# A change to a kernel

A Trainium2 kernel in raw Bass. Each change is traced through the code before it is run; then its result is given, and at the end why.

## The inputs

From the reference program:

~~~python
kernel_name = 'mk_seq_postln_d1_jaxref_r8_bc5ac0'
_drawn_inputs = setup_inputs
def setup_inputs(seed: int=0):
    np.random.seed(seed)
    _w = jnp.asarray
    def _L0_attn_setup():
        import jax, jax.numpy as jnp
        import numpy as np
        B, S, E, H = (2, 256, 512, 32)
        D = E // H
        ROPE_BASE = 10000.0
        MASK_VAL = -66504.0
        def _rope(x, cos, sin):
            x1, x2 = jnp.split(x, 2, axis=-1)
            return jnp.concatenate([x1 * cos - x2 * sin, x2 * cos + x1 * sin], axis=-1)
        key = jax.random.key(seed)
        k1, k2, k3, k4, k5 = jax.random.split(key, 5)
        return {'hidden_states': jax.random.normal(k1, (B, S, E), dtype=jnp.float32), 'qkv_w': jax.random.normal(k2, (E, 3 * E), dtype=jnp.float32) * 0.02, 'qkv_b': jax.random.normal(k3, (3 * E,), dtype=jnp.float32) * 0.02, 'out_w': jax.random.normal(k4, (E, E), dtype=jnp.float32) * 0.02, 'out_b': jax.random.normal(k5, (E,), dtype=jnp.float32) * 0.02}
    _L0_attn_in = _L0_attn_setup()
    def _L0_ffn_setup():
        import jax, jax.numpy as jnp
        import numpy as np
        NUM_EXPERTS = 8
        RANK = 32
        ALPHA = 16.0
        TOP_K = 2
        TEMPERATURE = 1.0
        GAMMA = 0.5
        SOFT_TOPK_TEMP = 0.5
        N_GRAM = 2
        EPS = 1e-06
        key = jax.random.key(seed)
        ks = jax.random.split(key, 6)
        d_in, d_out = (512, 512)
        Bsz, T = (4, 256)
        x = jax.random.normal(ks[0], (Bsz, T, d_in), dtype=jnp.float32)
        W = jax.random.normal(ks[1], (d_out, d_in), dtype=jnp.float32) / np.sqrt(d_in)
        b = jax.random.normal(ks[2], (d_out,), dtype=jnp.float32) * 0.01
        A = jax.random.normal(ks[3], (d_in, RANK), dtype=jnp.float32) / np.sqrt(d_in)
        Bmat = jax.random.normal(ks[4], (RANK, d_out), dtype=jnp.float32) * 0.01
        LiMEs = jax.random.normal(ks[5], (NUM_EXPERTS, RANK), dtype=jnp.float32) * 0.1
        return {'x': x, 'W': W, 'b': b, 'A': A, 'Bmat': Bmat, 'LiMEs': LiMEs}
    _L0_ffn_in = _L0_ffn_setup()
    _d = {'L0_attn_hidden_states': _L0_attn_in['hidden_states'], 'L0_attn_qkv_w': _L0_attn_in['qkv_w'], 'L0_attn_qkv_b': _L0_attn_in['qkv_b'], 'L0_attn_out_w': _L0_attn_in['out_w'], 'L0_attn_out_b': _L0_attn_in['out_b'], 'L0_ffn_W': _L0_ffn_in['W'], 'L0_ffn_b': _L0_ffn_in['b'], 'L0_ffn_A': _L0_ffn_in['A'], 'L0_ffn_Bmat': _L0_ffn_in['Bmat'], 'L0_ffn_LiMEs': _L0_ffn_in['LiMEs']}
    _x0 = _d['L0_attn_hidden_states']
    _d['L0_attn_hidden_states'] = jax.random.normal(jax.random.fold_in(jax.random.key(seed), 1), (2, 1024, 512), dtype=_x0.dtype)
    del _x0
    return _d
def setup_inputs(seed=0):
    import zlib
    import numpy as np
    out = dict(_drawn_inputs(seed))
    spreads = {}
    factors = {'L0_attn_qkv_w': 3.565,
     'L0_attn_qkv_b': 6.16,
     'L0_attn_out_w': 3.141,
     'L0_attn_out_b': 2.971,
     'L0_ffn_b': 8.0,
     'L0_ffn_A': 8.0,
     'L0_ffn_Bmat': 8.0,
     'L0_ffn_LiMEs': 8.0}
    for name, (base, spread) in spreads.items():
        noise = np.random.default_rng([zlib.crc32(name.encode()), seed]).standard_normal(out[name].shape)
        drawn = base * np.exp(spread * noise) if base else spread * noise
        out[name] = jnp.asarray(drawn.astype(out[name].dtype))
    for name, factor in factors.items():
        out[name] = (out[name] * factor).astype(out[name].dtype)
    return out
~~~

## The kernel

This version passes the check below. Parts that the changes do not touch are left out, as marked.

~~~python
import concourse.bass as bass
from concourse import mybir
from contextlib import ExitStack
F32, F32R, BF16 = mybir.dt.float32, mybir.dt.float32r, mybir.dt.bfloat16
ALU, ACT, AX = mybir.AluOpType, mybir.ActivationFunctionType, mybir.AxisListType
RMAX = bass.bass_isa.ReduceOp.max
P = 128
BATCH, SEQ, EMB, HEADS = 2, 1024, 512, 32
TOKENS = BATCH * SEQ
DIM = EMB // HEADS
HALF = DIM // 2
KT = EMB // P
HG = 4
GROUPS = BATCH * HEADS // HG
CHUNK = 512
PARTS = 3
# ... lines 17 to 20 left out
TILES = SEQ // P
RING = 3
# ... lines 23 to 25 left out
FFN = EMB + RANK
FH = FFN // 2
RC = 2 * P
RCHUNKS = TOKENS // RC
# ... lines 30 to 32 left out
LEAD = 7
# ... lines 34 to 43 left out
def load_q(sp, qk_scratch, g, q_dst, k_dst, loaded):
    qs, ks = qk_scratch
    for i, part in enumerate(Q_PARTS):
        src = qs[g, part, :, :].rearrange("o (r h) t -> (o r) h t", h=HG)
        sp.dma_start(q_dst[DIM * i:DIM * i + DIM, :, :], src).then_inc(loaded, 16)
    for lo, n in ((0, 3), (3, 2), (5, 1)):
        src = ks[g, 0:n, :, :].rearrange("o a (r h) t -> (o a r) h t", h=HG)
        sp.dma_start(k_dst[DIM * lo:DIM * (lo + n), :, :], src).then_inc(loaded, 16)
def load_chunk(sp, early, ctx_scratch, recip_scratch, b, ts, p):
    for blk in range(KT):
        src = ctx_scratch[bass.ds(b * 8 + 2 * blk, 2), :, :, ts]
        sp.dma_start(early.ctx_raw[p][:, blk, :], src.rearrange("o h d t -> (o h d) t")).then_inc(early.c_loaded[p], 16)
        src = recip_scratch[bass.ds(b * 8 + 2 * blk, 2), :, ts].rearrange("o h t -> (o h) t")
# ... lines 57 to 62 stand in the diff
        sem = lambda n: ctx.enter_context(nc.semaphore(n))
        self.wts = [(sb(f"{n}_hi", [P, KT, w], F32R), sb(f"{n}_lo", [P, KT, w], F32R)) for n, w in (("o", EMB), ("f", FFN))]
        self.w_raw = [sb("o_raw", [P, KT, EMB]), sb("f_raw", [P, KT, FFN])]
        chunks = [w[:, :, :].rearrange("p k e -> p (k e)")[:, 0:2 * KT * RC].rearrange("p (c k t) -> p c k t", c=2, k=KT)
# ... lines 67 to 72 stand in the diff
    ident, mask = consts
    xT, wqkv, bqk, bv, cos, sin2 = t["xT"], t["wqkv"], t["bqk"], t["bv"], t["cos"], t["sin2"]
    with ExitStack() as ctx:
        sb = lambda n, s, d=F32: ctx.enter_context(nc.sbuf_tensor(n, s, d))
        sem = lambda n: ctx.enter_context(nc.semaphore(n))
        w_raw = [first[0].bitcast(F32), first[1].bitcast(F32)]
        w_hi = sb("w_hi", [P, KT, 3 * EMB], F32R)
        w_lo = sb("w_lo", [P, KT, 3 * EMB], F32R)
        x_raw = sb("x_raw", [P, KT, CHUNK])
        x_hi = [sb(f"x_hi{i}", [P, KT, CHUNK], F32R) for i in range(2)]
        x_lo = [sb(f"x_lo{i}", [P, KT, CHUNK], F32R) for i in range(2)]
        cos_t = sb("cos_t", [P, SEQ])
        sin_t = sb("sin_t", [P, 2, SEQ])
        qk_bias = sb("qk_bias", [P, 8])
        v_bias = sb("v_bias", [P, EMB])
# ... lines 88 to 96 left out
        x_loaded, tables_loaded = sem("x_loaded"), sem("tables_loaded")
# ... lines 98 to 110 left out
        STORES = 2 * PARTS * 16
        X_TURN = 2
        PIECES = [(0, 256), (256, 512), (512, 1024), (1024, 1536)]
        PIECE_ORDER = [0, 1, 3, 2]
        def raw_piece(i):
            lo, hi = PIECES[i]
            return w_raw[lo // 512 % 2][:, :, lo % 512:lo % 512 + hi - lo]
        @block.sync
        def _(sp):
# ... lines 120 to 122 left out
            sp.dma_start(x_raw[:, 0:KT // 2, :], xT[:, 0:KT // 2, 0:CHUNK]).then_inc(x_head_loaded, 16)
            sp.dma_start(x_raw[:, KT // 2:, :], xT[:, KT // 2:, 0:CHUNK]).then_inc(x_loaded, 16)
# ... lines 125 to 132 left out
            with sp.Fori(0, BATCH) as b:
                for c in range(2):
# ... lines 135 to 139 left out
                    sp.dma_start(x_raw[:, :, :], xT[:, :, bass.ds(nxt, CHUNK)]).then_inc(x_loaded, 16)
# ... lines 141 to 149 left out
            for i in range(2):
                sp.wait_ge(stored[i], STORES * 4 + 1)
            sp.wait_ge(w_lo_done, 4)
            load_q(sp, qk_scratch, slice(0, 1), *first)
            for i in range(2):
                sp.wait_ge(stored[i], STORES * 4 * BATCH + 1)
            sp.wait_ge(x_loaded, 16 * 5)
        @block.scalar
        def _(act):
# ... lines 159 to 166 left out
            act.activation(x_hi[0][:, 0:KT // 2, :], x_raw[:, 0:KT // 2, :], ACT.Copy).then_inc(x_head_hi, 1)
            act.wait_ge(x_loaded, 16)
            act.activation(x_hi[0][:, KT // 2:, :], x_raw[:, KT // 2:, :], ACT.Copy).then_inc(x_hi_done, 1)
# ... lines 170 to 172 left out
            with act.Fori(0, BATCH) as b:
                for c in range(2):
                    for p in range(5):
# ... lines 176 to 187 left out
                        if p < 4:
                            act.wait_ge(rot_done, m + 1)
                            act.wait_ge(stored[p % 2], STORES * (4 * b + 2 * c + p // 2) + 1)
                            act.activation(parts[p % 2][:, 0], rotated[p % 2][:, :, :], ACT.Copy).then_inc(hi_done, 1)
                        if p == X_TURN:
                            act.wait_ge(x_loaded, 16 * (2 * b + c) + 32)
                            act.activation(x_hi[1 - c][:, :, :], x_raw[:, :, :], ACT.Copy).then_inc(x_hi_done, 1)
        @block.vector
        def _(dve):
            dve.sem_inc(v_free, 2)
            dve.sem_inc(ab_free, 2)
            def split_w(n):
                lo, hi = PIECES[PIECE_ORDER[n]]
                dve.wait_ge(w_hi_done, n + 1)
                dve.tensor_tensor(w_lo[:, :, lo:hi], raw_piece(PIECE_ORDER[n]), w_hi[:, :, lo:hi].bitcast(F32),
                                  ALU.subtract).then_inc(w_lo_done, 1)
            split_w(0)
            for wait, ks in ((x_head_hi, slice(0, KT // 2)), (x_hi_done, slice(KT // 2, KT))):
# ... lines 206 to 211 left out
            with dve.Fori(0, BATCH) as b:
                for c in range(2):
                    for p in range(5):
# ... lines 215 to 235 left out
                        if p < 4:
                            dve.wait_ge(v_done, m + 1)
                            dst = v_all[:, bass.ds(8 * b, 8), 4 * c + p, :]
# ... lines 239 to 245 left out
        def _(pool):
            pool.memset(ident[:, :], 0.0).then_inc(const_set, 1)
            pool.wait_ge(const_set, 1)
            pool.affine_select(out=ident[:, :], in_=ident[:, :], compare_op=ALU.not_equal, fill=1.0, base=0,
# ... lines 250 to 255 left out
            with pool.Fori(0, BATCH) as b:
# ... lines 257 to 267 left out
        def _(pe):
            with pe.Fori(0, BATCH) as b:
                for c in range(2):
                    pe.wait_ge(x_hi_done, 2 * b + c + 1)
                    terms = ((x_hi[c], w_hi), (x_lo[c], w_hi), (x_hi[c], w_lo))
                    for p in range(4):
# ... lines 274 to 276 left out
                        for half in range(2):
                            w0 = P * (2 * p + half)
                            for i, (xs, ws) in enumerate(terms):
                                if p == 0 and half == 0 and i == 1:
                                    pe.wait_ge(x_lo_done, 2 * b + c + 1)
                                for k in range(KT):
                                    last = pe.matmul(pair_ps[p % 2][:, half, :], ws[:, k, w0:w0 + P], xs[:, k, :],
                                                     start=(i + k == 0), stop=(i == 2 and k == KT - 1))
# ... lines 285 to 287 left out
                        for i, (xs, ws) in enumerate(terms):
                            for k in range(KT):
                                last = pe.matmul(v_ps[p % 2][:, :], xs[:, k, P * p:P * p + P], ws[:, k, 2 * EMB:3 * EMB],
                                                 start=(i + k == 0), stop=(i == 2 and k == KT - 1))
                        last.then_inc(v_done, 1)
def attention_block(nc, t, qk_scratch, v_all, ctx_scratch, sum_scratch, recip_scratch, first, consts, early):
    with ExitStack() as ctx:
        sb = lambda n, s, d=F32: ctx.enter_context(nc.sbuf_tensor(n, s, d))
        sem = lambda n: ctx.enter_context(nc.semaphore(n))
        NR = ROWS + PARTS
        ident, mask = consts
        q_sb = [first[0]] + [sb(f"q_sb{i}", [P, HG, SEQ], BF16) for i in range(1, RING)]
# ... lines 300 to 306 stand in the diff
        neg = sb("neg", [32, P])
        neg_rest = sb("neg_rest", [32, P])
        m_parts = [sb(f"m_parts{i}", [32, PARTS, P], BF16) for i in range(RING)]
        wts, w_raw = early.wts, early.w_raw
        st_ps = [ctx.enter_context(nc.psum_tensor(f"st_ps{i}", [P, 512], F32)) for i in range(3)]
        mx_ps = [ctx.enter_context(nc.psum_tensor(f"mx_ps{i}", [P, 512], F32)) for i in range(3)]
# ... lines 313 to 319 stand in the diff
        v_staged, evac_done, const_done = sem("v_staged"), sem("evac_done"), sem("const_done")
        dve_gate, pool_gate = sem("dve_gate"), sem("pool_gate")
# ... lines 322 to 328 stand in the diff
                body(g, g % RING, g // RING, lambda d, g=g: 0 <= g + d < GROUPS)
            with eng.Fori(0, (G1 - G0) // RING) as it:
                for g in range(G0, G0 + RING):
                    body(RING * it + g, g % RING, it + g // RING, lambda d: True)
            for g in range(G1, last):
                body(g, g % RING, g // RING, lambda d, g=g: 0 <= g + d < GROUPS)
        def turn(r, k, d):
            return k + ((r + d) // RING + 1)
        def mx_unit(g, s, h, extra=0):
            if isinstance(g, int) and g == -2:
                return 4 * (s - (NS - LEAD)) + h
            first = 4 * LEAD
            return (4 * NS + 1) * (g + 1) + (first + 4 * s + h + (1 if s >= M_STEP else 0) + extra)
# ... lines 342 to 351 left out
        def _(sp):
            def body(g, r, k, on):
                if on(2) and not (isinstance(g, int) and g == -2):
                    if on(-1):
                        sp.wait_ge(st_done, 4 * NS * g)
                    slot = (r + 2) % RING
                    load_q(sp, qk_scratch, span(g + 2), q_sb[slot], k_sb[slot], loaded[slot])
# ... lines 359 to 361 left out
                if on(-1):
                    slot = (r - 1) % RING
                    sp.wait_ge(evac_done, 2 * g)
                    for h in range(HG):
                        sp.dma_start(ctx_scratch[span(g - 1), h, :, :].rearrange("o d t -> (o d) t"),
                                     ctx_sb[slot][32 * h:32 * h + DIM, :]).then_inc(ctx_stored[slot], 16)
                    sp.dma_start(sum_scratch[span(g - 1), :, :].rearrange("o h t -> (o h) t"),
                                 ctx_sb[slot][DIM:P:32, :]).then_inc(ctx_stored[slot], 16)
                if on(1):
                    slot = (r + 1) % RING
                    sp.wait_ge(m_split, g + 2)
                    for part in range(PARTS):
                        sp.dma_start(q_sb[slot][ROWS + part:ROWS + part + 1, :, :].rearrange("o h (i q) -> o (h i) q", q=P),
                                     m_parts[slot][:, part, :]).then_inc(m_row[slot], 16)
                if isinstance(g, int) and g == GROUPS - 2:
                    for slot in range(RING):
                        sp.wait_ge(ctx_stored[slot], STORES * len(range(slot, GROUPS // BATCH, RING)) + 1)
                    sp.dma_start(early.sums[:, 0, :], by_batch(sum_scratch)[:, 0, :]).then_inc(early.sums_in, 16)
                if isinstance(g, int) and g == GROUPS - 1:
                    sp.wait_ge(early.recip_done, 1)
                    sp.dma_start(by_batch(recip_scratch)[:, 0, :], early.recips[:, 0, :]).then_inc(early.recip_out, 16)
                    sp.wait_ge(early.recip_out, 16)
                    sp.wait_ge(fw_lo, 2)
# ... lines 385 to 392 stand in the diff
                pool.memset(k_sb[i][ROWS:ROWS + PARTS, :, :], 1.0).then_inc(const_done, 1)
                pool.wait_ge(const_done, 2 * i + 1)
                pool.memset(v_sb[i][:, :, :, DIM:32], 1.0).then_inc(const_done, 1)
                pool.wait_ge(const_done, 2 * i + 2)
            for i, (hi, lo) in enumerate(wts):
                pool.wait_ge(fw_hi, i + 1)
                pool.tensor_tensor(lo[:, :, :], w_raw[i][:, :, :], hi[:, :, :].bitcast(F32), ALU.subtract)\
                    .then_inc(fw_lo, 1)
            def body(g, r, k, on):
                for s in range(NS):
                    if s == 0 and on(1):
                        if on(-1):
                            pool.wait_ge(st_done, 4 * NS * (g - 1) + (4 * LAG + 1))
                        src = v_all[:, span(g + 1), :, :].rearrange("p o j (h d) -> p (o j) h d", h=HG)
                        pool.sem_inc(pool_gate, 1)
                        pool.tensor_copy(v_sb[(r + 1) % RING][:, :, :, 0:DIM], src).then_inc(v_staged, 1)
# ... lines 409 to 415 left out
                    if s == M_STEP + 1 and on(1):
                        slot = (r + 1) % RING
# ... lines 418 to 421 left out
                        pool.tensor_copy(m_parts[slot][:, 0, :], neg[:, :]).then_inc(m_rest, 1)
                        pool.wait_ge(m_rest, 3 * g + 4)
                        pool.tensor_tensor(neg_rest[:, :], neg[:, :], m_parts[slot][:, 0, :], ALU.subtract).then_inc(m_rest, 1)
                        pool.wait_ge(m_rest, 3 * g + 5)
                        pool.sem_inc(pool_gate, 1)
                        pool.tensor_copy(m_parts[slot][:, 1, :], neg_rest[:, :]).then_inc(m_rest, 1)
                        pool.wait_ge(m_rest, 3 * g + 6)
                        pool.tensor_tensor(m_parts[slot][:, 2, :], neg_rest[:, :], m_parts[slot][:, 1, :],
                                           ALU.subtract).then_inc(m_split, 1)
            turns(pool, body, -1, GROUPS)
        @block.scalar
        def _(act):
            for i in range(RING):
                act.sem_inc(ctx_stored[i], 1)
            act.wait_ge(fw_loaded, 32)
            for i, (hi, lo) in enumerate(wts):
                act.activation(hi[:, :, :], w_raw[i][:, :, :], ACT.Copy).then_inc(fw_hi, 1)
            def body(g, r, k, on):
                for s in range(NS):
                    if s == LAG and on(-1):
                        act.wait_ge(pv_done, NS * g)
                        act.activation(ctx_sb[(r - 1) % RING][:, 512:], o_ps[:, 1, :], ACT.Copy).then_inc(evac_done, 1)
                    if s == NS - 1 and on(0):
                        act.wait_ge(pv_done, NS * g + (LAST_0 + 1))
                        if not (isinstance(g, int) and g < RING):
                            act.wait_ge(ctx_stored[r], STORES * k + 1)
                        act.activation(ctx_sb[r][:, 0:512], o_ps[:, 0, :], ACT.Copy).then_inc(evac_done, 1)
                    if on(0):
                        lo, hi = q_range(s)
                        w = hi - lo
# ... lines 452 to 457 left out
            turns(act, body, -1, GROUPS + 1)
        @block.vector
        def _(dve):
            def body(g, r, k, on):
                for s in range(NS):
# ... lines 463 to 468 left out
                    if s == NS - LEAD and on(1):
                        dve.wait_ge(max_done, mx_unit(g, s - 1, HG - 1) + 1)
                        a = mx_a[(r + 1) % RING][:, :, TILES // 2:TILES]
# ... lines 472 to 478 left out
                    for h in range(HG):
                        dve.wait_ge(mx_done, mx_unit(g, s, h) + 1)
                        bank = mx_bank(g, r, s, h)
                        slot = (r + d) % RING
                        dst = mx_a[slot][:, h, i:i + 1] if half == 0 else mx_b[:, h, i - 4:i - 3]
# ... lines 484 to 490 left out
            turns(dve, body, -2, GROUPS - 1)
            dve.wait_ge(early.sums_in, 16)
            dve.reciprocal(early.recips[:, 0, :], early.sums[:, 0, :]).then_inc(early.recip_done, 1)
        @block.tensor
        def _(pe):
            def score(g, r, s, h):
                j, half = STEPS[s]
                lo, hi = q_range(s)
# ... lines 499 to 501 left out
                pe.matmul(bank[:, 0:hi - lo], k_sb[r][0:NR, h, P * j:P * j + P], q_sb[r][0:NR, h, lo:hi],
                          start=True, stop=True).then_inc(st_done, 1)
            def maxima(slot, unit, bank, ms, h):
                i, half = MSTEPS[ms]
                lo, hi = 512 * half, min(P * (i + 1), 512 * (half + 1))
                if not (isinstance(unit, int) and unit < 3):
                    pe.wait_ge(max_done, unit - 2)
                pe.matmul(mx_ps[bank][:, 0:hi - lo], q_sb[slot][0:ROWS, h, P * i:P * i + P],
                          k_sb[slot][0:ROWS, h, lo:hi], start=True, stop=True).then_inc(mx_done, 1)
            def values(g, r, s):
                j, half = STEPS[s]
                lo, hi = q_range(s)
# ... lines 514 to 521 left out
                for h in range(HG):
                    last = pe.matmul(o_ps[32 * h:32 * h + 32, half, lo - 512 * half:hi - 512 * half],
                                     v_sb[r][:, j, h, :], probs[s % PRING][:, h, 0:hi - lo],
                                     start=(j == 0), stop=(j == (3 if half == 0 else 7)))
                last.then_inc(pv_done, 1)
            def body(g, r, k, on):
                for s in range(NS):
                    d, ms = (1, s + LEAD) if s < NS - LEAD else (2, s + LEAD - NS)
                    if s == 0 and isinstance(g, int) and g == 0:
                        pe.wait_ge(const_done, 2 * RING)
                    if s == 0 and on(0):
                        pe.wait_ge(m_row[r], 16 * PARTS * turn(r, k, 0))
                    if ms == 0 and on(d):
                        pe.wait_ge(loaded[(r + d) % RING], LOADS * turn(r, k, d))
                    if s == M_STEP and on(1):
                        unit, bank = m_unit(g, r, on)
                        pe.wait_ge(comb_done, g + 2)
                        pe.wait_ge(max_done, unit - 2)
                        pe.transpose(mx_ps[bank][0:32, 0:P], mx_a[(r + 1) % RING][:, :, :].rearrange("p h i -> p (h i)"),
                                     ident[:, :]).then_inc(mx_done, 1)
                    for h in range(HG):
                        if on(0):
                            score(g, r, s, h)
                        if on(d):
                            maxima((r + d) % RING, mx_unit(g, s, h), mx_bank(g, r, s, h), ms, h)
                    if s >= LAG and on(0):
                        values(g, r, s - LAG)
                    if s < LAG and on(-1):
                        values(g - 1, (r - 1) % RING, s - LAG + NS)
            turns(pe, body, -2, GROUPS + 1)
def ffn_block(nc, t, v_all, ctx_scratch, sum_scratch, recip_scratch, ident, early, out):
    (o_hi, o_lo), (f_hi, f_lo) = early.wts
    ctx_raw, recip_b, c_loaded = early.ctx_raw, early.recip_b, early.c_loaded
    with ExitStack() as ctx:
        sb = lambda n, s, d=F32: ctx.enter_context(nc.sbuf_tensor(n, s, d))
        sem = lambda n: ctx.enter_context(nc.semaphore(n))
        two = lambda n, s, d=F32: [sb(f"{n}{i}", s, d) for i in range(2)]
        x_rows, x_bias = two("x_rows", [P, 2, EMB]), two("x_bias", [P, 2, EMB])
        ctx_n = sb("ctx_n", [P, KT, 2, P])
        ctx_hi, ctx_lo = two("ctx_hi", [P, KT, 2, P], F32R), two("ctx_lo", [P, KT, 2, P], F32R)
        y_sb, n1 = two("y_sb", [P, 2, EMB]), two("n1", [P, 2, EMB])
        n1_bias = two("n1_bias", [P, 2, EMB])
        nt_hi, nt_lo = two("nt_hi", [P, KT, P], F32R), two("nt_lo", [P, KT, P], F32R)
        res = v_all[:, :, :, :].rearrange("p g j f -> p (g j f)").rearrange("p (c a e) -> p c a e", c=RCHUNKS, a=2)
        z_sb = sb("z_sb", [P, RCHUNKS, 2, RANK])
        h_sl = sb("h_sl", [P, RCHUNKS, EXPERTS])
        o_bias, f_bias = sb("o_bias", [P, EMB]), sb("f_bias", [P, EMB])
# ... lines 569 to 575 stand in the diff
        lm_diag = sb("lm_diag", [RCHUNKS * EXPERTS, RCHUNKS * RANK])
        weight_t = sb("weight_t", [RCHUNKS * EXPERTS, P])
        route = lambda n: sb(n, [P, RCHUNKS, EXPERTS])
        d_sl, logits, prob, top, gate, weight = map(route, ("d_sl", "logits", "prob", "top", "gate", "weight"))
        stat = sb("stat", [P, RCHUNKS])
        peak, peak_all, coef = sb("peak", [P, 2]), sb("peak_all", [P, 2]), sb("coef", [P, 2])
        zp = sb("zp", [P, RCHUNKS * 2, RANK])
        zp_parts = sb("zp_parts", [P, RCHUNKS * 2, 3, RANK], F32R)
        zpt = sb("zpt", [3 * RANK, 2 * RCHUNKS, P], F32R)
        a_ps = [ctx.enter_context(nc.psum_tensor(f"a_ps{i}", [P, 512], F32)) for i in range(2)]
# ... lines 586 to 588 left out
        cn_done, ch_done, cl_done = sem("cn_done"), sem("ch_done"), sem("cl_done")
        a_done, y_done, bn_done, mv_done = sem("a_done"), sem("y_done"), sem("bn_done"), sem("mv_done")
        std_done, rstd_done, shift_done, n1_done = sem("std_done"), sem("rstd_done"), sem("shift_done"), sem("n1_done")
        xb_done, nb_done = sem("xb_done"), sem("nb_done")
        t_done, nh_done, nl_done = sem("t_done"), sem("nh_done"), sem("nl_done")
        f_done, r_done = sem("f_done"), sem("r_done")
        chain, peak_done, reduced = sem("chain"), sem("peak_done"), sem("reduced")
        e_in, e_out = sem("e_in"), sem("e_out")
        diag_zero, diag_in = sem("diag_zero"), sem("diag_in")
        w_ready = sem("w_ready")
        wt_done, wt_copied, mix_done = sem("wt_done"), sem("wt_copied"), sem("mix_done")
        zh_done, zp_ready, zt_done, zpt_done = sem("zh_done"), sem("zp_ready"), sem("zt_done"), sem("zpt_done")
        b_hi, b_ready = sem("b_hi"), sem("b_ready")
# ... lines 602 to 608 stand in the diff
                body(c, c % 2, c // 2, lambda d, c=c: 0 <= c + d < RCHUNKS)
            with eng.Fori(0, (T1 - T0) // 2) as it:
                for c in (T0, T0 + 1):
                    body(2 * it + c, c % 2, it + c // 2, lambda d: True)
            for c in range(T1, RCHUNKS + 1):
                body(c, c % 2, c // 2, lambda d, c=c: 0 <= c + d < RCHUNKS)
        span = lambda c, n=1: slice(c, c + n) if isinstance(c, int) else bass.ds(c, n)
        def d_bank(i):
            return a_ps[i][:, :] if i < 2 else f_ps[i - 2][:, 0, :]
        @block.sync
# ... lines 619 to 625 stand in the diff
                    sp.wait_ge(cn_done, c + 1)
                    sp.wait_ge(xb_done, c + 1)
                    lo = 2 * RC * v + RC * p
                    ts = slice(lo, lo + RC) if isinstance(v, int) else bass.ds(lo, RC)
                    load_chunk(sp, early, ctx_scratch, recip_scratch, b, ts, p)
                    load_x(c, p)
            load_x(0, 0)
            sp.dma_start(o_bias[:, :], t["bo"].partition_broadcast(P)).then_inc(biases_in, 16)
            sp.dma_start(f_bias[:, :], t["bf"].partition_broadcast(P)).then_inc(biases_in, 16)
# ... lines 635 to 640 stand in the diff
            sp.dma_start(by_batch(recip_scratch)[:, 1, :], early.recips[:, 1, :]).then_inc(early.recip_out, 16)
            for i in range(3):
                sp.dma_start(b_raw[RANK * i:RANK * i + RANK, :], t["bmat"]).then_inc(consts_in, 16)
            sp.wait_ge(early.recip_out, 32)
            with sp.Fori(0, RCHUNKS // BATCH // 2) as v:
                load(1, v)
            sp.wait_ge(diag_zero, 1)
            for c in range(RCHUNKS):
                sp.dma_start(lm_diag[EXPERTS * c:EXPERTS * (c + 1), RANK * c:RANK * (c + 1)],
                             t["limes"].rearrange("(e r) -> e r", e=EXPERTS)).then_inc(diag_in, 16)
            with sp.Fori(0, RCHUNKS // 2) as it:
                for p in range(2):
                    sp.wait_ge(n1_done, 4 * it + (2 * RCHUNKS + 2 * p + 2))
                    sp.dma_start(out[bass.ds(2 * it + p, 1), :, :].rearrange("o p (a e) -> (o p) a e", a=2), n1[p][:, :, :])\
                        .then_inc(out_stored[p], 16)
            for p in range(2):
                sp.wait_ge(out_stored[p], 16 * RCHUNKS // 2 + 1)
        @block.gpsimd
        def _(pool):
            pool.sem_inc(xb_done, 2)
            pool.memset(lm_diag[:, :], 0.0).then_inc(diag_zero, 1)
            pool.wait_ge(biases_in, 48)
# ... lines 663 to 669 stand in the diff
                        ins = pool.tensor_tensor(x_bias[q][:, a, :], x_rows[q][:, a, :], o_bias[:, :], ALU.add)
                    ins.then_inc(xb_done, 1)
                if on(0):
                    pool.wait_ge(n1_done, 2 * c + 2)
                    pool.wait_ge(r_done, 9 * c + 6)
                    for a in range(2):
                        ins = pool.tensor_tensor(n1_bias[p][:, a, :], n1[p][:, a, :], f_bias[:, :], ALU.add)
                    ins.then_inc(nb_done, 1)
            turns(pool, body)
# ... lines 679 to 681 left out
        def _(act):
            for i in range(2):
                act.sem_inc(out_stored[i], 1)
            def normalise(c, p, rows):
                act.wait_ge(mv_done, 2 * c + 2)
                act.wait_ge(eps_set, 1)
                act.activation(std[:, :], mv[:, :, 1], ACT.Sqrt, bias=eps[:, 0:1]).then_inc(std_done, 1)
                act.wait_ge(shift_done, c + 1)
# ... lines 690 to 692 left out
            def body(c, p, k, on):
                if on(-1):
                    for a in range(2):
                        act.wait_ge(t_done, 2 * c + (a - 1))
                        act.activation(nt_hi[a][:, :, :], t_ps[a][:, :].rearrange("p (k q) -> p k q", k=KT), ACT.Copy)\
                            .then_inc(nh_done, 1)
                if on(1):
                    act.wait_ge(cn_done, c + 4)
                    act.activation(ctx_hi[1 - p][:, :, :, :], ctx_n[:, :, :, :], ACT.Copy).then_inc(ch_done, 1)
                if on(0):
                    normalise(c, p, lambda a: y_sb[p][:, a, :])
            turns(act, body)
            act.wait_ge(consts_in, 48)
            act.activation(b_parts[:, :], b_raw[:, :], ACT.Copy).then_inc(b_hi, 1)
            act.wait_ge(e_in, 1)
# ... lines 708 to 713 stand in the diff
            for i in range(RCHUNKS // 2):
                act.wait_ge(zt_done, i + 1)
                act.activation(zpt[:, 4 * i:4 * i + 4, :], t_ps[i % 2][0:3 * RANK, :].rearrange("p (j q) -> p j q", j=4),
                               ACT.Copy).then_inc(zpt_done, 1)
            with act.Fori(0, RCHUNKS // 2) as it:
                for p in range(2):
                    act.wait_ge(out_stored[p], 16 * it + 1)
                    normalise(2 * it + (RCHUNKS + p), p, lambda a: d_bank(2 * p + a))
        @block.vector
        def _(dve):
            links = [0]
            def link(ins):
                links[0] += 1
                ins.then_inc(chain, 1)
                dve.wait_ge(chain, links[0])
# ... lines 729 to 739 stand in the diff
                dve.scalar_tensor_tensor(out=shift[:, :], in0=mv[:, :, 0], scalar=-1.0, in1=rstd[:, :], op0=ALU.mult,
                                         op1=ALU.mult).then_inc(shift_done, 1)
            def body(c, p, k, on):
                if on(-1):
                    for a in range(2):
                        dve.wait_ge(nh_done, 2 * c + (a - 1))
                        dve.tensor_tensor(nt_lo[a][:, :, :], t_ps[a][:, :].rearrange("p (k q) -> p k q", k=KT),
                                          nt_hi[a][:, :, :].bitcast(F32), ALU.subtract).then_inc(nl_done, 1)
                if on(1):
                    q = 1 - p
                    dve.wait_ge(c_loaded[q], CL * (k + ((p + 1) // 2 + 1)))
                    if on(0):
                        dve.wait_ge(cl_done, c + 1)
# ... lines 753 to 756 left out
                    if isinstance(c, int) and c == 0:
                        dve.wait_ge(early.sums_in, 32)
                        dve.reciprocal(early.recips[:, 1, :], early.sums[:, 1, :]).then_inc(early.recip_done, 1)
                    dve.wait_ge(ch_done, c + 2)
                    dve.tensor_tensor(ctx_lo[q][:, :, :, :], ctx_n[:, :, :, :], ctx_hi[q][:, :, :, :].bitcast(F32),
                                      ALU.subtract).then_inc(cl_done, 1)
                if on(0):
                    dve.wait_ge(xb_done, c + 3)
                    for a in range(2):
                        dve.wait_ge(a_done, 2 * c + (a + 1))
# ... lines 767 to 773 stand in the diff
                                      ALU.subtract).then_inc(b_ready, 1)
                if on(-1):
                    q = 1 - p
                    dve.wait_ge(nb_done, c)
                    for a in range(2):
                        dve.wait_ge(f_done, 2 * c + (a - 1))
                        o = res[:, span(c - 1), a, :].rearrange("p o e -> p (o e)")
                        dve.tensor_tensor(o[:, 0:FH], f_ps[a][:, 0, 0:FH], n1_bias[q][:, a, 0:FH], ALU.add).then_inc(r_done, 1)
                        dve.tensor_tensor(o[:, FH:EMB], f_ps[a][:, 1, 0:EMB - FH], n1_bias[q][:, a, FH:EMB],
                                          ALU.add).then_inc(r_done, 1)
                        dve.tensor_copy(z_sb[:, span(c - 1), a, :].rearrange("p o e -> p (o e)"),
                                        f_ps[a][:, 1, EMB - FH:FH]).then_inc(r_done, 1)
# ... lines 786 to 788 left out
                    dve.tensor_tensor(z_lm[:, :, :], f_ps[1][:, 1, EMB - FH:FH].unsqueeze(1).to_broadcast([P, EXPERTS, RANK]),
# ... lines 790 to 823 left out
                .then_inc(w_ready, 1)
            dve.wait_ge(wt_done, 1)
            dve.tensor_copy(weight_t[:, :], t_ps[0][0:RCHUNKS * EXPERTS, 0:P]).then_inc(wt_copied, 1)
            dve.wait_ge(mix_done, 1)
            mix = t_ps[1][:, 0:RCHUNKS * RANK].rearrange("p (c r) -> p c r", c=RCHUNKS)
            for a in range(2):
                ins = dve.scalar_tensor_tensor(out=zp[:, a::2, :], in0=z_sb[:, :, a, :], scalar=SCALING, in1=mix,
                                               op0=ALU.mult, op1=ALU.mult)
            ins.then_inc(e_in, 1)
            dve.wait_ge(e_in, 3)
# ... lines 834 to 845 stand in the diff
                for i, (lhs, rhs) in enumerate(terms):
                    for k in range(KT):
# ... lines 848 to 854 stand in the diff
                        pe.wait_ge(n1_done, 2 * c + (a - 1))
                        for kk in range(KT):
# ... lines 857 to 867 stand in the diff
                        pe.wait_ge(r_done, 9 * c + (5 * a + 3))
                        hi = lambda kk: nt_hi[a][:, kk, :]
                        lo = lambda kk: nt_lo[a][:, kk, :]
                        for half in range(2):
                            last = split_product(f_ps[a][:, half, 0:FH], ((hi, f_hi), (lo, f_hi), (hi, f_lo)), FH, FH * half)
                        last.then_inc(f_done, 1)
            turns(pe, body)
            def rows(n):
                if n >= 4:
                    pe.wait_ge(n1_done, 2 * RCHUNKS + n - 3)
                pe.matmul(d_bank(n % 4), ident[:, :], res[:, n // 2, n % 2, :], start=True, stop=False)
            def gated(n):
                pe.wait_ge(zpt_done, n // 4 + 1)
                pe.matmul(d_bank(n % 4), zpt[:, n, :], b_parts[:, :], start=False, stop=True).then_inc(d_done, 1)
# ... lines 882 to 885 left out
            pe.transpose(t_ps[0][0:RCHUNKS * EXPERTS, 0:P], weight[:, :, :].rearrange("p c e -> p (c e)"), ident[:, :])\
# ... lines 887 to 893 left out
            for i in range(RCHUNKS // 2):
                if i >= 2:
                    pe.wait_ge(zpt_done, i - 1)
                for j in range(4):
                    last = pe.transpose(t_ps[i % 2][0:3 * RANK, P * j:P * j + P],
                                        zp_parts[:, 4 * i + j, :, :].rearrange("p i r -> p (i r)").bitcast(F32), ident[:, :])
# ... lines 900 to 906 left out
def build(nc, t, out):
    with ExitStack() as ctx:
        dram = lambda n, s, d: nc.dram_tensor(n, s, d, kind="Internal").ap()
        qk_scratch = [dram(f"{n}_scratch", [GROUPS, PARTS, DIM * HG, SEQ], BF16) for n in "qk"]
        ctx_scratch = dram("ctx_scratch", [GROUPS, HG, DIM, SEQ], F32)
        sum_scratch = dram("sum_scratch", [GROUPS, HG, SEQ], F32)
        recip_scratch = dram("recip_scratch", [GROUPS, HG, SEQ], F32)
        sb = lambda c, n, s, d: c.enter_context(nc.sbuf_tensor(n, s, d))
        with ExitStack() as early:
            v_all = sb(early, "v_all", [P, GROUPS, TILES, HG * DIM], F32)
            consts = sb(early, "ident", [P, P], F32), sb(early, "mask", [P, 512], F32)
            first = [sb(early, f"{n}_sb0", [P, HG, SEQ], BF16) for n in "qk"] + [early.enter_context(nc.semaphore("loaded0"))]
            project_block(nc, t, qk_scratch, v_all, first, consts)
            prepared = Early(nc, early)
            attention_block(nc, t, qk_scratch, v_all, ctx_scratch, sum_scratch, recip_scratch, first, consts, prepared)
            ffn_block(nc, t, v_all, ctx_scratch, sum_scratch, recip_scratch, consts[0], prepared, out)
def kernel(L0_attn_hidden_states, L0_attn_qkv_w, L0_attn_qkv_b, L0_attn_out_w, L0_attn_out_b, L0_ffn_W, L0_ffn_b,
           L0_ffn_A, L0_ffn_Bmat, L0_ffn_LiMEs):
    import numpy as np
    import concourse.bacc as bacc
    from concourse.bass_utils import run_bass_kernel_spmd
    c = np.ascontiguousarray
    x = np.asarray(L0_attn_hidden_states).reshape(TOKENS, EMB)
    rows = lambda w: c(np.asarray(w).reshape(KT, P, -1).transpose(1, 0, 2))
    def pairs(w):
        w = np.asarray(w).reshape(-1, 3, 2, 4, HG, 2, HALF)
        qk = w[:, 0:2].transpose(0, 1, 2, 5, 3, 6, 4).reshape(len(w), 2 * EMB)
        return qk, w[:, 2].reshape(len(w), EMB)
# ... lines 935 to 937 left out
    ang = np.arange(SEQ, dtype=np.float32)[None, :] * inv_freq[np.arange(P) % 32 // HG][:, None]
    cos, sin = np.cos(ang).astype(np.float32), np.sin(ang).astype(np.float32)
    arrays = {
        "xT": rows(x.T), "x": c(x.reshape(RCHUNKS, P, 2 * EMB)),
# ... lines 942 to 949 left out
    out = nc.dram_tensor("out", (RCHUNKS, P, 2 * EMB), F32, kind="ExternalOutput").ap()
    build(nc, t, out)
    r = run_bass_kernel_spmd(nc, [arrays], core_ids=[0])
    return r.results[0]["out"].reshape(BATCH, SEQ, EMB)
~~~

## The check

Each version is built for the chip and then run in the instruction-level simulator with its race detector on. The run must end, and the outputs must be finite and agree with the reference within bounds. A version can fail by a data race, a semaphore race, a deadlock, NaN or inf, wrong values, a read of memory that it has not written, or a refusal by the build. The simulator fills memory that was never written with NaN and refuses most reads of bytes that still belong to an earlier tile.

## Change 1, to the kernel above

~~~diff
--- before.py
+++ after.py
@@ -57,6 +57,7 @@
         sp.dma_start(early.recip_b[p][:, blk, :], src.unsqueeze(1).to_broadcast([8, DIM, RC])).then_inc(early.c_loaded[p], 16)
 def by_batch(scratch):
     return scratch.rearrange("(b g) h t -> b (g h t)", b=BATCH).rearrange("b (p f) -> p b f", p=P)
+CTX_STORES = 5 * 16
 class Early:
     def __init__(self, nc, ctx):
         sb = lambda n, s, d=F32: ctx.enter_context(nc.sbuf_tensor(n, s, d))
@@ -67,6 +68,8 @@
                   for w in self.w_raw]
         self.ctx_raw, self.recip_b = ([c[:, i] for i in range(2)] for c in chunks)
         self.sums, self.recips = sb("sums", [P, BATCH, SEQ * HEADS // P]), sb("recips", [P, BATCH, SEQ * HEADS // P])
+        self.ctx_sb = [sb(f"ctx_sb{i}", [P, SEQ]) for i in range(RING)]
+        self.ctx_stored = [sem(f"ctx_stored{i}") for i in range(RING)]
         self.c_loaded = [sem(f"c_loaded{i}") for i in range(2)]
         self.sums_in, self.recip_done, self.recip_out = sem("sums_in"), sem("recip_done"), sem("recip_out")
 def project_block(nc, t, qk_scratch, v_all, first, consts):
@@ -300,7 +303,7 @@
         k_sb = [first[1]] + [sb(f"k_sb{i}", [P, HG, SEQ], BF16) for i in range(1, RING)]
         v_sb = [sb(f"v_sb{i}", [P, TILES, HG, 32]) for i in range(RING)]
         probs = [sb(f"probs{i}", [P, HG, 512]) for i in range(PRING)]
-        ctx_sb = [sb(f"ctx_sb{i}", [P, SEQ]) for i in range(RING)]
+        ctx_sb, ctx_stored = early.ctx_sb, early.ctx_stored
         scratch = [sb(f"scratch{i}", [P, 512], BF16) for i in range(3)]
         mx_a = [sb(f"mx_a{i}", [P, HG, TILES]) for i in range(RING)]
         mx_b = sb("mx_b", [P, HG, TILES // 2])
@@ -313,7 +316,6 @@
         o_ps = ctx.enter_context(nc.psum_tensor("o_ps", [P, 2, 512], F32))
         loaded = [first[2]] + [sem(f"loaded{i}") for i in range(1, RING)]
         m_row = [sem(f"m_row{i}") for i in range(RING)]
-        ctx_stored = [sem(f"ctx_stored{i}") for i in range(RING)]
         st_done, exp_done, mask_done, pv_done = sem("st_done"), sem("exp_done"), sem("mask_done"), sem("pv_done")
         mx_done, max_done, comb_done = sem("mx_done"), sem("max_done"), sem("comb_done")
         m_split, m_rest = sem("m_split"), sem("m_rest")
@@ -322,7 +324,7 @@
         fw_loaded, fw_hi, fw_lo = sem("fw_loaded"), sem("fw_hi"), sem("fw_lo")
         block = ctx.enter_context(nc.Block())
         LOADS = 9 * 16
-        STORES = 5 * 16
+        STORES = CTX_STORES
         G0, G1 = 1, 13
         def turns(eng, body, first, last):
             for g in range(first, G0):
@@ -385,8 +387,6 @@
                     for p in range(2):
                         load_chunk(sp, early, ctx_scratch, recip_scratch, 0, slice(RC * p, RC * p + RC), p)
             turns(sp, body, -2, GROUPS + 1)
-            for slot in range(RING):
-                sp.wait_ge(ctx_stored[slot], STORES * len(range(slot, GROUPS, RING)) + 1)
         @block.gpsimd
         def _(pool):
             for i in range(RING):
@@ -569,7 +569,7 @@
         lm = sb("lm", [P, EXPERTS, RANK])
         b_raw = sb("b_raw", [3 * RANK, EMB])
         b_parts = sb("b_parts", [3 * RANK, EMB], F32R)
-        eps = sb("eps", [P, 1])
+        eps, root_eps = sb("eps", [P, 1]), sb("root_eps", [P, 1])
         bn, mv = sb("bn", [P, 2, 6]), sb("mv", [P, 2, 2])
         std, rstd, shift = sb("std", [P, 2]), sb("rstd", [P, 2]), sb("shift", [P, 2])
         z_lm = sb("z_lm", [P, EXPERTS, RANK])
@@ -602,7 +602,8 @@
         d_done, dve_gate = sem("d_done"), sem("dve_gate3")
         out_stored = [sem(f"out_stored{i}") for i in range(2)]
         block = ctx.enter_context(nc.Block())
-        CL = (2 * KT + 1) * 16
+        x_loaded = [sem(f"x_rows_in{i}") for i in range(2)]
+        CL = 2 * KT * 16
         T0, T1 = 1, RCHUNKS - 1
         def turns(eng, body):
             for c in range(-1, T0):
@@ -619,7 +620,7 @@
         def _(sp):
             def load_x(c, p):
                 sp.dma_start(x_rows[p][:, :, :], t["x"][span(c), :, :].rearrange("o p (a e) -> (o p) a e", a=2))\
-                    .then_inc(c_loaded[p], 16)
+                    .then_inc(x_loaded[p], 16)
             def load(b, v):
                 for p in range(2):
                     c = RCHUNKS // BATCH * b + 2 * v + p
@@ -635,6 +636,8 @@
             sp.dma_start(lm[:, :, :], t["limes"].partition_broadcast(P).rearrange("p (e r) -> p e r", e=EXPERTS))\
                 .then_inc(biases_in, 16)
             load_x(1, 1)
+            for slot in range(RING):
+                sp.wait_ge(early.ctx_stored[slot], CTX_STORES * len(range(slot, GROUPS, RING)) + 1)
             sp.dma_start(early.sums[:, 1, :], by_batch(sum_scratch)[:, 1, :]).then_inc(early.sums_in, 16)
             load(0, 1)
             sp.wait_ge(early.recip_done, 2)
@@ -663,7 +666,7 @@
             def body(c, p, k, on):
                 if on(1):
                     q = 1 - p
-                    pool.wait_ge(c_loaded[q], CL * (k + ((p + 1) // 2 + 1)))
+                    pool.wait_ge(x_loaded[q], 16 * (k + ((p + 1) // 2 + 1)))
                     if on(-1):
                         pool.wait_ge(y_done, 2 * c)
                     for a in range(2):
@@ -708,6 +711,7 @@
             act.activation(prob[:, :, :], logits[:, :, :], ACT.Exp, scale=GAMMA).then_inc(e_out, 1)
             act.wait_ge(e_in, 2)
             act.activation(gate[:, :, :], logits[:, :, :], ACT.Exp, scale=-2.0).then_inc(e_out, 1)
+            act.activation(root_eps[:, :], eps[:, :], ACT.Sqrt)
             act.wait_ge(e_in, 3)
             for i in (0, 2):
                 act.activation(zp_parts[:, :, i, :], zp[:, :, :], ACT.Copy).then_inc(zh_done, 1)
@@ -729,11 +733,12 @@
             dve.sem_inc(cn_done, 2)
             dve.sem_inc(r_done, 18)
             dve.memset(eps[:, :], LN_EPS).then_inc(eps_set, 1)
-            def statistics(c):
+            def aggregate(c):
                 for a in range(2):
                     dve.wait_ge(bn_done, 2 * c + (a + 1))
                     dve.sem_inc(dve_gate, 1)
                     dve.bn_aggr(mv[:, a, :], bn[:, a, :]).then_inc(mv_done, 1)
+            def scales(c):
                 dve.wait_ge(std_done, c + 1)
                 dve.reciprocal(rstd[:, :], std[:, :]).then_inc(rstd_done, 1)
                 dve.wait_ge(rstd_done, c + 1)
@@ -767,7 +772,8 @@
                         dve.tensor_tensor(y_sb[p][:, a, :], a_ps[a][:, :], x_bias[p][:, a, :], ALU.add).then_inc(y_done, 1)
                         dve.wait_ge(y_done, 2 * c + (a + 1))
                         dve.bn_stats(bn[:, a, :], y_sb[p][:, a, :]).then_inc(bn_done, 1)
-                    statistics(c)
+                    aggregate(c)
+                    scales(c)
                 if isinstance(c, int) and c == RCHUNKS:
                     dve.wait_ge(b_hi, 1)
                     dve.tensor_tensor(b_parts[2 * RANK:, :], b_raw[2 * RANK:, :], b_parts[2 * RANK:, :].bitcast(F32),
@@ -834,12 +840,22 @@
             dve.wait_ge(zh_done, 1)
             dve.tensor_tensor(zp_parts[:, :, 1, :], zp[:, :, :], zp_parts[:, :, 0, :].bitcast(F32), ALU.subtract)\
                 .then_inc(zp_ready, 1)
-            with dve.Fori(0, RCHUNKS // 2) as it:
+            def tile_stats(n, i, a):
+                dve.wait_ge(d_done, n + 1)
+                dve.bn_stats(bn[:, a, :], d_bank(i)).then_inc(bn_done, 1)
+            def second_norm(c, p, ahead):
+                tile_stats(2 * c + 1, 2 * p + 1, 1)
+                aggregate(RCHUNKS + c)
+                if ahead:
+                    dve.wait_ge(mv_done, 2 * c + (2 * RCHUNKS + 1))
+                    tile_stats(2 * c + 2, (2 * p + 2) % 4, 0)
+                scales(RCHUNKS + c)
+            tile_stats(0, 0, 0)
+            with dve.Fori(0, RCHUNKS // 2 - 1) as it:
                 for p in range(2):
-                    for a in range(2):
-                        dve.wait_ge(d_done, 4 * it + (2 * p + a + 1))
-                        dve.bn_stats(bn[:, a, :], d_bank(2 * p + a)).then_inc(bn_done, 1)
-                    statistics(2 * it + (RCHUNKS + p))
+                    second_norm(2 * it + p, p, True)
+            for p in range(2):
+                second_norm(RCHUNKS - 2 + p, p, p == 0)
         @block.tensor
         def _(pe):
             def split_product(dst, terms, width=EMB, col=0):
@@ -848,7 +864,16 @@
                         last = pe.matmul(dst, lhs(k), rhs[:, k, col:col + width], start=(i + k == 0),
                                          stop=(i == 2 and k == KT - 1))
                 return last
+            def project(c, p, a):
+                hi = lambda kk: ctx_hi[p][:, kk, a, :]
+                lo = lambda kk: ctx_lo[p][:, kk, a, :]
+                split_product(a_ps[a][:, :], ((hi, o_hi), (lo, o_hi), (hi, o_lo))).then_inc(a_done, 1)
             def body(c, p, k, on):
+                if on(0):
+                    pe.wait_ge(cl_done, c + 1)
+                    if on(-1):
+                        pe.wait_ge(y_done, 2 * c - 1)
+                    project(c, p, 0)
                 if on(-1):
                     q = 1 - p
                     for a in range(2):
@@ -857,11 +882,7 @@
                             last = pe.transpose(t_ps[a][:, P * kk:P * kk + P], n1[q][:, a, P * kk:P * kk + P], ident[:, :])
                         last.then_inc(t_done, 1)
                 if on(0):
-                    pe.wait_ge(cl_done, c + 1)
-                    for a in range(2):
-                        hi = lambda kk: ctx_hi[p][:, kk, a, :]
-                        lo = lambda kk: ctx_lo[p][:, kk, a, :]
-                        split_product(a_ps[a][:, :], ((hi, o_hi), (lo, o_hi), (hi, o_lo))).then_inc(a_done, 1)
+                    project(c, p, 1)
                 if on(-1):
                     for a in range(2):
                         pe.wait_ge(nl_done, 2 * c + (a - 1))
~~~

### Trace

1. The hunks, in order:
   - `CTX_STORES = 5 * 16` is new.
   - `Early` gains `ctx_sb` (three `[P, SEQ]` tensors) and `ctx_stored` (three semaphores).
   - The attention block takes both from `early`, in two hunks.
   - `STORES = CTX_STORES`.
   - The attention sync queue loses its final `ctx_stored` waits.
   - `root_eps` `[P, 1]` is new in the FFN block.
   - `x_loaded` semaphores are new there, and `CL` drops from `(2 * KT + 1) * 16` to `2 * KT * 16`.
   - `load_x` increments `x_loaded[p]`.
   - The FFN sync queue waits on `ctx_stored` before reading `sum_scratch`.
   - Pool waits on `x_loaded`.
   - Scalar gains a Sqrt into `root_eps`.
   - `statistics` splits into `aggregate` and `scales`, called together in `body`.
   - The second norm takes the next tile's `bn_stats` early.
   - PE projects half 0 before the transposes of the previous chunk.

2. Do stores still in flight meet reused memory? The deleted lines waited until every slot's `ctx_stored` was full. The last groups' DMAs read `ctx_sb[slot]` and write `ctx_scratch` and `sum_scratch`. `ctx_sb` now lives in `early`, so no FFN tensor is laid over it. The scratch read by `sp.dma_start(early.sums[:, 1, :], ...)` sits after the moved waits. Slot 0 has groups 0, 3, ..., 15, six of them: 80*6 + 1 = 481. The +1 is Scalar's `act.sem_inc(ctx_stored[i], 1)`. `load(0, 1)` reads batch 0, whose stores were awaited at `g == GROUPS - 2`. `load(1, v)` comes later on the same queue, after the full waits. Ordered.

3. Do the load counts match? `load_chunk` issues two DMAs for each of KT = 4 blocks, 8*16 = 128 = the new `CL`. `load_x` adds 16 per turn to `x_loaded`. For body(-1), q = 0, p = 1, k = -1, so Pool waits 16*(-1 + 1 + 1) = 16, and DVE waits 128 on `c_loaded[0]`. For body(0), q = 1, p = 0, k = 0: 16 and 128. For body(1), q = 0, p = 1, k = 0: 32 and 256. `load` still waits `xb_done` before refilling `x_rows`, and `cn_done` before refilling `ctx_raw`. The counts agree.

4. `act.activation(root_eps..., eps..., ACT.Sqrt)`: has `eps` been written? `normalise` on the same queue has already waited `eps_set`. Nobody reads `root_eps`, and the operand forms are legal for ScalarE. Closed.

5. Could PE's early projection overwrite a bank still being read? For c = 0 there is no previous chunk. For c = 1, `y_done` of 1 means DVE has read `a_ps[0]` of chunk 0. In general 2c - 1 is the half-0 add of chunk c-1. Half 1 follows the waits `n1_done, 2 * c + (a - 1)`, and at a = 1 the normalisation of chunk c-1 is complete, which required both adds of that chunk. Can the moved `cl_done, c + 1` wait stall? DVE raises it in the `on(1)` part of body(c-1), before the adds of c-1, so it needs no transpose of c-1. No cycle arises there.

6. The second norm, first trip: `tile_stats(0, 0, 0)`, then second_norm(0, 0): tile 1 into `bn[:, 1]`, and aggregate(8) waits `bn_done` 17 and 18. Before tile 2 overwrites `bn[:, 0]`, `mv_done` 17 is awaited, which is the aggregation of half 0. Tile 3 overwrites `bn[:, 1]` after scales(8), where `std_done` 9 implies Scalar's `mv_done` 18. Middle trip, c = 3, p = 1: tile 7 in bank 3, ahead tile 8 in (2 + 2) % 4 = 0, with `mv_done` 23 = 2*11 + 1. Last: c = 7 has `ahead` False and takes tile 15 with aggregate(15). All 16 tiles are covered once.

7. Does the early tile create a cycle with PE? DVE now waits `d_done` 2c + 3 before scales of chunk c. `rows(n)` for n = 2c + 2 >= 4 waits `n1_done` 16 + 2c - 1, the first half of chunk c-1, already normalised from an earlier scales. Those two functions alone make no cycle. Whether PE issues some `rows` far ahead of `gated` is decided in lines 882 to 885 and 900 to 906, left out. It stays undecided and no fault is claimed.

8. Space: FFN now coexists with `ctx_sb`, 3 * 1024 * 4 = 12288 bytes per partition. Does it fit? Whatever lives in `early`, in bytes:
   - `v_all` 16*8*64*4 = 32768
   - `ident` 512 and `mask` 2048
   - `first` two at 8192 = 16384
   - `wts` 2*8192 + 2*8704 = 33792
   - `w_raw` 8192 + 8704 = 16896
   - `sums` and `recips` 4096
   - `ctx_sb` 12288

   Total 118784. RANK = 32 is taken from the inputs and EXPERTS = 8 likewise.

9. FFN tensors, in bytes:
   - `x_rows`, `x_bias` 16384
   - `ctx_n` 4096
   - `ctx_hi`, `ctx_lo` 16384
   - `y_sb`, `n1` 16384
   - `n1_bias` 8192
   - `nt_hi`, `nt_lo` 8192
   - `z_sb` 2048, `h_sl` 256
   - `o_bias`, `f_bias` 4096
   - `lm` 1024
   - `b_raw`, `b_parts` 4096
   - `eps`, `root_eps`, `bn`, `mv`, `std`, `rstd`, `shift` 96
   - `z_lm` 1024
   - `lm_diag` 1024 and `weight_t` 512
   - six route tiles 1536
   - `stat` and the peaks 56
   - `zp` 2048, `zp_parts` 6144, `zpt` 8192

   Total 101784. `res` is a view.

10. Sum: 118784 + 101784 = 220568 bytes per partition. The Trainium skill's SBUF page gives 224 KiB active less 16 KiB descriptor scratch, about 208 KiB = 212992. The excess is 7576 bytes. Before the change the same sum is 220568 - 12288 - 4 = 208276, which fits with 4716 spare. No tensor of `early` is released before the FFN block: every one is entered on the `early` stack, `first` and `w_raw` included.

11. Weighing: orderings, counts and reuse close where printed. The riskiest reordering is the early tile read against PE's lead, part of which is not printed. The space total is met first, at build, independent of any schedule. It would fail to materialise only if the build's limit were nearer the full 224 KiB, since the line that makes the `nc` object is left out. The forecast is a refusal for lack of SBUF when the FFN tensors are allocated.

Verdict before the run: the build refuses it (chance of passing: 30 in 100).

### Result

The version was refused by the build.

~~~text
AssertionError: ran out of SBUF while allocating tensor zpt (dt.float32r[96, 16, 128]); need 8192B, have 224B (base=229120, top=229344)
  line 972, in kernel: build(nc, t, out)
  line 943, in build: ffn_block(nc, t, v_all, ctx_scratch, sum_scratch, recip_scratch, consts[0], prepared, out)
  line 584, in ffn_block: zpt = sb("zpt", [3 * RANK, 2 * RCHUNKS, P], F32R)
  line 556, in <lambda>: sb = lambda n, s, d=F32: ctx.enter_context(nc.sbuf_tensor(n, s, d))
~~~

## Trying a fix

Steps 8 to 10 found it: `zpt` needs 8192 bytes and has 224, so 7968 are missing after the 12288 of `ctx_sb` moved to `early`. The message's top, 229344, already excludes whatever stands below base 229120. `n1_bias`, two F32 tensors of 4096, can reuse `ctx_sb` slots 0 and 1 once their stores are complete.

~~~diff
--- before.py
+++ after.py
@@ -561,5 +561,5 @@
         ctx_hi, ctx_lo = two("ctx_hi", [P, KT, 2, P], F32R), two("ctx_lo", [P, KT, 2, P], F32R)
         y_sb, n1 = two("y_sb", [P, 2, EMB]), two("n1", [P, 2, EMB])
-        n1_bias = two("n1_bias", [P, 2, EMB])
+        n1_bias = [early.ctx_sb[i][:, :].rearrange("p (a e) -> p a e", a=2) for i in range(2)]
         nt_hi, nt_lo = two("nt_hi", [P, KT, P], F32R), two("nt_lo", [P, KT, P], F32R)
         res = v_all[:, :, :, :].rearrange("p g j f -> p (g j f)").rearrange("p (c a e) -> p c a e", c=RCHUNKS, a=2)
@@ -676,4 +676,7 @@
                     pool.wait_ge(n1_done, 2 * c + 2)
                     pool.wait_ge(r_done, 9 * c + 6)
+                    if isinstance(c, int) and c == 0:
+                        for slot in range(2):
+                            pool.wait_ge(early.ctx_stored[slot], CTX_STORES * len(range(slot, GROUPS, RING)) + 1)
                     for a in range(2):
                         ins = pool.tensor_tensor(n1_bias[p][:, a, :], n1[p][:, a, :], f_bias[:, :], ALU.add)
~~~

The views free 8192 bytes, so `zpt` should end at 229120 with 224 spare; a further SBUF tensor in the left-out lines could still overflow. Pool waits for 481 and 401 before its first write there, so all slot 0 and 1 stores have finished reading. Those stores were issued in the attention block and need nothing from Pool, so no cycle follows. The larger remaining risk is the early `d_done` wait against PE's unprinted order of `rows` and `gated`. Chance of passing: 74 in 100.

The patched version failed with a data race.

~~~text
RaceCondition: Single-core race (core 0)
WRITE(mv) without proper synchronization with prior op READ(mv) which is DVE instruction #1612, but this WRITE is only synchronized with DVE instructions through #1611.
Prior Instruction I-8313 : DVE TensorScalarPtr wait:S[rstd_done]>=R[DVE_tmp_8308] out=[dt.float32@shift_set:[[2, 128], [1, 2]]] in=[dt.float32@mv_set:[[4, 128], [2, 2]], -1, dt.float32@rstd_set:[[2, 128], [1, 2]]] op0=AluOpType.mult reverse0=False op1=AluOpType.mult reverse1=False apply_transpose=False is_tensor_scalar_addr=False is_scalar_tensor_tensor=True is_tensor_tensor_scan=False negate_second_output=False  update:S[shift_done]++1
Current Instruction I-8328 : DVE BNStatsAggregate out=[dt.float32@mv_set:[[4, 128], [1, 2]]] in=[dt.float32@bn_set:[[12, 128], [1, 6]]]  update:S[mv_done]++1
~~~

### A second try, on top of the first

The space fault is gone: this build ran, and a race that the refusal hid now shows. `scales(c)` ends with the `scalar_tensor_tensor` that reads `mv[:, :, 0]` into `shift`. The next write of `mv` is the half-0 `bn_aggr` of chunk c + 1. Formerly its `bn_done` wait counted a `bn_stats` issued after that read. Change 1 issues `tile_stats(2 * c + 2, ...)` before `scales`, so the half-0 wait can pass on an increment older than the read: the message has the read as #1612 and synchronization only through #1611. Queue order alone does not order this write after the read. The repair waits for `shift_done` RCHUNKS + c before the second norm's `aggregate`. That keeps the early tile; `body` takes both tiles after `scales` and needs nothing.

~~~diff
--- before.py
+++ after.py
@@ -849,4 +849,5 @@
             def second_norm(c, p, ahead):
                 tile_stats(2 * c + 1, 2 * p + 1, 1)
+                dve.wait_ge(shift_done, RCHUNKS + c)
                 aggregate(RCHUNKS + c)
                 if ahead:
~~~

Scalar's `shift_done, c + 1` wait shows one increment per chunk from zero, so RCHUNKS + c is exactly the previous chunk's read: 8 at c = 0, 15 at c = 7. It is already issued, so no cycle arises. `bn` rewrites are covered by `mv_done` and by `std_done`. The run got past the first early tile, which makes a large lead of `rows` over `gated` unlikely. Space is unchanged. Unprinted waits remain the main risk. Chance of passing: 86 in 100.

The patched version passed the check.

The run confirms the space found for `zpt` and the order on `mv`; the version was not run on a chip. Both patches cure their faults. At c = 0 the `shift_done` wait adds nothing, since `tile_stats(0, 0, 0)` already follows `scales`. Given up: Pool's first `n1_bias` write now waits for slots 0 and 1.

"already excludes whatever stands below base": top is only the upper limit. "need nothing from Pool" holds for FFN Pool alone; attention's stores need its `v_sb` and `m_parts`. PE's lead was a guess at left-out lines.

## Why change 1 failed

Every tensor on an `ExitStack` keeps its bytes until that stack closes. In the passing kernel `ctx_sb` stood on the attention block's own stack, so its bytes were free again when the FFN tensors were placed. On `early` it lives through `ffn_block`.

The second fault, which the refusal hid, follows another rule: the check asks that a DVE write follow a semaphore wait that covers the earlier DVE read of the same bytes, or an explicit drain after that read, and a count raised by an instruction ahead of that read does not cover it. In the passing kernel both `bn_stats` of a chunk came after the previous chunk's `shift`, so each `bn_done` wait covered the read of `mv`. With half 0 taken early, only the half-1 wait still does.

On a chip. The build refuses this version, so no program exists and nothing reaches a chip.

The trace in hindsight. The forecast was right. Step 10 decided it, on the sums of steps 8 and 9, and named the real cause.

Step 10, "The excess is 7576 bytes": the shortfall is 8192 - 224 = 7968. Its "4716 spare" before the change is also off; with growth of 12292 bytes it is 12292 - 7968 = 4324, slightly more if `root_eps` is padded.

Step 11, "only if the build's limit were nearer the full 224 KiB", suggests an escape that was not there: top is 229344, 32 below 229376, and the build still refused. Likely the 16 KiB lies below the first tensor: 229120 - 16384 = 212736, against 212376 by the trace's sum without `zpt`. The message does not show this.

Step 7 left PE's order in unprinted lines undecided; the patched version ran to its end, so that order makes no deadlock there.

Step 11, "orderings, counts and reuse close where printed", claims too much, as the first try's run showed with its data race. Step 6 followed `bn` but not `mv`, which `scales` still reads after the early tile.

To carry over. When a change moves a buffer from a block's own `ExitStack` to one that outlives it, add up everything live in the next block, its late allocations included, in bytes against the space left. When it moves an instruction earlier, check which other buffers' reads and writes its semaphore count used to cover.
